# A change to a kernel

A Trainium2 kernel in raw Bass. Each change is traced through the code before it is run; then its result is given, and at the end why.

## The inputs

From the reference program:

~~~python
kernel_name = 'mk_adj_preln_d2_adj_512_bb5bd6'
~~~

The reference program's inputs, by name, type and shape:

~~~text
x: float32 [64, 256, 512]
adj: float32 [64, 256, 256]
L0_gnn_Wq_w: float32 [512, 512]
L0_gnn_Wq_b: float32 [512]
L0_gnn_Wk_w: float32 [512, 512]
L0_gnn_Wk_b: float32 [512]
L0_gnn_Wv_w: float32 [512, 512]
L0_gnn_Wv_b: float32 [512]
L1_gnn_W: float32 [512, 512]
L1_gnn_b: float32 [512]
~~~

## The kernel

This version passes the check below. Parts that the changes do not touch are left out, as marked.

~~~python
import concourse.bass as bass
from concourse import mybir
from contextlib import ExitStack
B, N, D = 64, 256, 512
P = 128
NT = N // P
DC = D // P
HD = D // 2
EPS = 1e-5
def gnn_program(nc, x, adj, wq, bq, wk, bk, wv, bv, w, b, out):
    fp32, f32r = mybir.dt.float32, mybir.dt.float32r
    ALU, ACT, AX = mybir.AluOpType, mybir.ActivationFunctionType, mybir.AxisListType
    ctx = ExitStack()
    with ctx:
        def sb(name, shape, dt=fp32):
            return ctx.enter_context(nc.sbuf_tensor(name, shape, dt))
        def sem(name):
            return ctx.enter_context(nc.semaphore(name))
        def sems(name, n=2):
            return [sem(f"{name}{k}") for k in range(n)]
        m_hi, m_lo = sb("m_hi", [P, DC, D], f32r), sb("m_lo", [P, DC, D], f32r)
        with nc.sbuf_tensor("wt", [P, 7, 2, HD + 2], fp32) as wt:
            pass
        wt_lo, wt_hi = sb("wt_lo", [P, 7, 2, HD + 2], f32r), sb("wt_hi", [P, 7, 2, HD + 2], f32r)
        c_cols = sb("c_cols", [P, 4, 2, 2])
        w_hi, w_lo = sb("w_hi", [P, DC, D], f32r), sb("w_lo", [P, DC, D], f32r)
        u_col = sb("u_col", [P, DC])
        bb_col = sb("bb_col", [P, 1])
        bv_row, b_row = sb("bv_row", [P, D]), sb("b_row", [P, D])
        ident = sb("ident", [P, P])
        ones = sb("ones", [P, P])
        minus_half = sb("minus_half", [P, NT])
        bq_col, bk_col = sb("bq_col", [P, DC]), sb("bk_col", [P, DC])
        c_part, u_part, bb_part, bb_out = sb("c_part", [P, D]), sb("u_part", [P, D]), sb("bb_part", [P, 1]), sb("bb_out", [P, DC])
        x_in = sb("x_in", [P, NT, D])
        adj_in = sb("adj_in", [P, NT, N])
        adj_blocks = sb("adj_blocks", [P, NT, N])
        dn_row = sb("dn_row", [P, N])
        dn_wide, dn_turned = sb("dn_wide", [P, 32]), sb("dn_turned", [P, 32])
        dn_dram = nc.dram_tensor("dn_scratch", (NT, P // 32, 32), fp32, kind="Internal").ap()
        h = sb("h", [P, NT, D])
        h_dram = nc.dram_tensor("h_scratch", (N, D), fp32, kind="Internal").ap()
        h_blocks, ht = sb("h_blocks", [P, DC, N]), sb("ht", [P, DC, N])
        ht_hi, ht_lo = sb("ht_hi", [P, DC, N], f32r), sb("ht_lo", [P, DC, N], f32r)
        with nc.sbuf_tensor("ht_sum", [P, 4, 2, P], fp32) as ht_sum:
            pass
        ht_sum_lo, ht_sum_hi = sb("ht_sum_lo", [P, 4, 2, P], f32r), sb("ht_sum_hi", [P, 4, 2, P], f32r)
        g_hi, g_lo = sb("g_hi", [P, DC, N], f32r), sb("g_lo", [P, DC, N], f32r)
        adjt = sb("adjt", [P, NT, N])
        e = sb("e", [P, NT, N])
        p = sb("p", [P, NT, N])
        p_hi, p_lo = sb("p_hi", [P, NT, N], f32r), sb("p_lo", [P, NT, N], f32r)
        with nc.sbuf_tensor("v", [P, NT, 2, HD + 2], fp32) as v:
# ... lines 54 to 57 left out
        xb = sb("xb", [P, NT, D])
        unused_x = sb("unused_x", [P, NT, D])
        hat_hi, hat_lo = sb("hat_hi", [P, NT, N], f32r), sb("hat_lo", [P, NT, N], f32r)
        h1_hi, h1_lo = sb("h1_hi", [P, NT, D], f32r), sb("h1_lo", [P, NT, D], f32r)
        z_hi, z_lo = sb("z_hi", [P, DC, N], f32r), sb("z_lo", [P, DC, N], f32r)
        late = sb("late", [P, 4, NT * D])
        wq_in = late[:, 0:2, :].rearrange("p a (c d) -> p (a c) d", d=D)
        wk_in = late[:, 2:4, :].rearrange("p a (c d) -> p (a c) d", d=D)
        x1, h1, x1b, y = (late[:, k, :].rearrange("p (t d) -> p t d", t=NT) for k in range(4))
        wv_in, w_in = sb("wv_in", [P, DC, D]), sb("w_in", [P, DC, D])
        adj_kept, unused_a = sb("adj_kept", [P, NT, N]), sb("unused_a", [P, NT, N])
        x_sum, neg_mean, x_square = sb("x_sum", [P, NT]), sb("neg_mean", [P, NT]), sb("x_square", [P, NT])
        st_1, mv_1 = sb("st_1", [P, NT, 6]), sb("mv_1", [P, NT, 2])
        ve_x, ve_1 = sb("ve_x", [P, NT]), sb("ve_1", [P, NT])
        rs_x, rs_1 = sb("rs_x", [P, NT]), sb("rs_1", [P, NT])
# ... lines 73 to 75 left out
        rsum, rsum1 = sb("rsum", [P, NT]), sb("rsum1", [P, NT])
# ... lines 77 to 79 left out
        ps = ctx.enter_context(nc.psum_tensor("ps", [P, 8, 512], fp32))
        G, Z, HT, O1 = 0, 2, 2, 4
        O = (6, 2)
        VA, VB, VC, VD = 4, 5, 6, 7
        W_BANKS = (0, 1, 4, 5)
        WV_BANKS = (6, 7, 2, 3)
        U_BANK = 6
        WARM_BANK = 7
        B11, T3, B21, B22, T1, T2, T4 = range(7)
        S1, S2, S3, S4 = range(4)
        V1, V2, V3, V4, V5, V6, V7 = range(7)
# ... lines 91 to 94 left out
        m_done, wvt_done, wvt_kept = sem("m_done"), sem("wvt_done"), sems("wvt_kept")
        m_hi_ready, m_lo_ready = sem("m_hi_ready"), sem("m_lo_ready")
        t_ready, wt_hi_ready, wt_lo_ready = sem("t_ready"), sem("wt_hi_ready"), sem("wt_lo_ready")
        c_cols_ready, c_cols_done = sem("c_cols_ready"), sem("c_cols_done")
# ... lines 99 to 101 left out
        x_loaded, adj_loaded, stored = sem("x_loaded"), sem("adj_loaded"), sem("stored")
        xb_loaded, h_stored, h_blocks_loaded = sem("xb_loaded"), sem("h_stored"), sem("h_blocks_loaded")
        ht_ready = sems("ht_ready")
        x_sum_ready, neg_mean_ready, x_square_ready = sem("x_sum_ready"), sem("neg_mean_ready"), sem("x_square_ready")
        ve_x_done, rs_x_done, ln_x_ready = sem("ve_x_done"), sem("rs_x_done"), sem("ln_x_ready")
# ... lines 107 to 109 left out
        h_ready = sems("h_ready")
        rsum_ready, rsum1_ready, dn_ready, d_ready = (
            sem("rsum_ready"), sem("rsum1_ready"), sem("dn_ready"), sem("d_ready"))
        blocks_loaded, adjt_ready = sem("blocks_loaded"), sem("adjt_ready")
        dn_turned_ready, dn_stored, dn_row_loaded = sem("dn_turned_ready"), sem("dn_stored"), sem("dn_row_loaded")
        ht_done, ht_hi_ready, ht_lo_ready = sems("ht_done"), sems("ht_hi_ready"), sems("ht_lo_ready")
        vk_ready = sems("vk_ready")
        g_done, g_hi_ready, g_lo_ready = sems("g_done"), sems("g_hi_ready"), sems("g_lo_ready")
        v_done, v_hi_ready, v_lo_ready = sems("v_done", 7), sems("v_hi_ready", 3), sems("v_lo_ready", 3)
# ... lines 119 to 130 left out
        s_sum_ready, sd_ready, x1b_ready = sem("s_sum_ready"), sem("sd_ready"), sems("x1b_ready")
        o1_done, y_ready = sems("o1_done"), sems("y_ready")
        block = ctx.enter_context(nc.Block())
        def load_blocks(sp, graph):
            rows = graph.rearrange("(i r t q j) -> q r t i j", i=N // 32, r=32, t=NT, q=P // 32, j=32)
# ... lines 136 to 145 left out
        def steps(eng, step):
            step(0, prev=False, main=False, ahead=True)
            step(1, prev=False, main=True, ahead=True)
            step(2, prev=True, main=True, ahead=True, older=False)
            with eng.Fori(3, B - 1) as this:
                step(this, prev=True, main=True, ahead=True)
            step(B - 1, prev=True, main=True, ahead=True, second=False)
            step(B, prev=True, main=True, ahead=False, second=False)
            step(B + 1, prev=True, main=False, ahead=False, second=False)
        @block.sync
        def _(sp):
            for o in range(DC):
                sp.dma_start(wk_in[:, o, :], wk[o * P:(o + 1) * P, :]).then_inc(wqk_loaded[o], 16)
            sp.dma_start(x_in[:], x[0].rearrange("(t p) d -> p t d", p=P)).then_inc(x_loaded, 16)
            sp.dma_start(wv_in[:], wv.rearrange("(c p) d -> p c d", p=P)).then_inc(wv_loaded, 16)
            sp.dma_start(adj_in[:], adj[0].rearrange("(t p) n -> p t n", p=P)).then_inc(adj_loaded, 16)
            sp.dma_start(xb[:], x[0].rearrange("(t p) d -> p t d", p=P)).then_inc(xb_loaded, 16)
# ... lines 163 to 168 stand in the diff
                    sp.wait_ge(rsum_ready, this)
                    sp.dma_start(adj_in[:], adj_next.rearrange("(t p n) -> p t n", p=P, n=N)).then_inc(adj_loaded, 16)
                if prev and ahead:
                    sp.wait_ge(h_ready[0], this + 1)
                    sp.wait_ge(h_ready[1], this + 1)
                    if older:
                        sp.wait_ge(h_blocks_loaded, (this - 2) * (16 * P // 32))
                    sp.dma_start(h_dram.rearrange("(t p) d -> p t d", p=P), h[:]).then_inc(h_stored, 16)
                if prev and ahead:
                    sp.wait_ge(h_stored, (this - 1) * 16)
# ... lines 179 to 195 stand in the diff
                        sp.wait_ge(dn_row_loaded, (this - 1) * 16)
                    for t in range(NT):
                        sp.dma_start(dn_dram[t], dn_turned[t::32, :]).then_inc(dn_stored, 16)
                    sp.wait_ge(dn_stored, this * (16 * NT))
                    if prev:
                        sp.wait_ge(s_sum_ready, this - 1)
                    sp.dma_start(dn_row[:], dn_dram.rearrange("t q c -> (t q c)").partition_broadcast(P)).then_inc(
                        dn_row_loaded, 16)
# ... lines 204 to 209 stand in the diff
                        sp.dma_start(out[this - 2, t * P:(t + 1) * P, :], y[:, t, :]).then_inc(stored, 16)
            steps(sp, step)
            sp.wait_ge(stored, B * 16 * NT)
        @block.gpsimd
        def _(pool):
            pool.memset(dn_wide[:], 0.0)
            pool.memset(ident[:], 0.0)
            pool.memset(minus_half[:], -0.5).then_inc(ident_zero, 1)
            pool.wait_ge(ident_zero, 1)
            pool.affine_select(out=ident[:], in_=ident[:], compare_op=ALU.not_equal, fill=1.0,
# ... lines 220 to 225 stand in the diff
                pool.wait_ge(ht_ready[1], this)
                pool.tensor_tensor(ht_sum[:, S1], a21, a22, ALU.add).then_inc(ht_sum_ready, 1)
                pool.tensor_tensor(ht_sum[:, S3], a11, a21, ALU.subtract).then_inc(ht_sum_ready, 1)
                pool.wait_ge(ht_sum_ready, 4 * this - 3)
                pool.tensor_tensor(ht_sum[:, S2], ht_sum[:, S1], a11, ALU.subtract).then_inc(ht_sum_ready, 1)
                pool.wait_ge(ht_sum_ready, 4 * this - 1)
                pool.tensor_tensor(ht_sum[:, S4], a12, ht_sum[:, S2], ALU.subtract).then_inc(ht_sum_ready, 1)
            def ht_sums_low(this):
                pool.wait_ge(ht_sum_ready, 4 * this)
                for k in range(2):
                    pair = slice(2 * k, 2 * k + 2)
                    pool.wait_ge(ht_sum_hi_ready, 2 * this - 1 + k)
                    pool.tensor_tensor(ht_sum_lo[:, pair], ht_sum[:, pair], ht_sum_hi[:, pair].bitcast(fp32),
                                       ALU.subtract).then_inc(ht_sum_lo_ready, 1)
            def step(this, prev, main, ahead, older=True, second=True):
                if prev:
                    pool.wait_ge(adjt_ready, this - 1)
                    pool.wait_ge(p_ready[1], this - 1)
                    if main:
                        pool.wait_ge(ht_lo_ready[1], this)
                    for t in range(NT):
# ... lines 247 to 258 stand in the diff
                    if prev:
                        pool.wait_ge(d_ready, this - 1)
                        pool.wait_ge(dn_turned_ready, this - 1)
                    pool.wait_ge(rsum_ready, this)
                    pool.tensor_tensor(rsum1[:], rsum[:], ones[:, 0:NT], ALU.add).then_inc(rsum1_ready, 1)
# ... lines 264 to 279 stand in the diff
                    pool.wait_ge(xb_loaded, this * 16)
# ... lines 281 to 289 stand in the diff
            act.dma_start(bq_col[:], bq.rearrange("(c p) -> p c", p=P),
                          allow_slow_non_contiguous=True).then_inc(columns_loaded, 16)
            act.dma_start(bk_col[:], bk.rearrange("(c p) -> p c", p=P),
                          allow_slow_non_contiguous=True).then_inc(columns_loaded, 16)
# ... lines 294 to 297 left out
            def m_high():
                for c in range(DC):
                    act.wait_ge(m_done, c + 1)
                    act.activation(m_hi[:, c, :], ps[:, W_BANKS[c], :], ACT.Copy).then_inc(m_hi_ready, 1)
            def wvt_keep():
                for c in range(2, DC):
                    act.wait_ge(wvt_done, c + 1)
# ... lines 305 to 310 stand in the diff
                    elif block in (B21, B22):
                        act.wait_ge(wvt_kept[1], 2)
# ... lines 313 to 321 stand in the diff
            def keep_p1(this):
                act.wait_ge(v_done[V1], this)
                act.activation(v_p1[:], ps[:, VA, 0:HD + 2], ACT.Copy).then_inc(v_p1_ready, 1)
            def keep_p5(this):
                act.wait_ge(v_done[V5], this)
                act.activation(v_p5[:], ps[:, VC, 0:HD], ACT.Copy).then_inc(v_p5_ready, 1)
            def ht_sums_high(this):
                for k in range(2):
                    pair = slice(2 * k, 2 * k + 2)
                    act.wait_ge(ht_sum_ready, 4 * this - 1 + k)
                    act.activation(ht_sum_hi[:, pair], ht_sum[:, pair], ACT.Copy).then_inc(ht_sum_hi_ready, 1)
            def g_high(j, this):
                act.wait_ge(g_done[j], this)
                for m in range(2 * j, 2 * j + 2):
                    last = act.activation(g_hi[:, m, :], ps[:, G + j, m % 2 * N:m % 2 * N + N],
                                          ACT.Identity, bias=u_col[:, m:m + 1])
                last.then_inc(g_hi_ready[j], 1)
            def layer_norm_x(this, prev, older):
                act.wait_ge(ln_x_ready, this + 1)
                if prev and older:
                    act.wait_ge(h_stored, (this - 2) * 16)
                for t in range(NT):
                    act.activation(h[:, t, :], x_in[:, t, :], ACT.Relu, scale=rs_x[:, t:t + 1],
                                   bias=nb_x[:, t:t + 1]).then_inc(h_ready[t], 1)
            def x_sums(graph):
                act.wait_ge(x_loaded, graph * 16)
                for t in range(NT):
                    last = act.activation(unused_x[:, t, :], x_in[:, t, :], ACT.Copy, accum_out=x_sum[:, t:t + 1])
                last.then_inc(x_sum_ready, 1)
            def x_squares(graph):
                act.wait_ge(neg_mean_ready, graph)
                for t in range(NT):
# ... lines 354 to 365 stand in the diff
                    hat_high(this - 1)
                if main:
                    if not prev:
                        act.wait_ge(u_ready, 1)
# ... lines 370 to 374 left out
                                       bias=nb_1[:, t:t + 1])
                        act.activation(h1_hi[:, t, :], x1[:, t, :], ACT.Relu, scale=sc_1[:, t:t + 1],
                                       bias=nb_1[:, t:t + 1]).then_inc(h1_ready[t], 1)
                if main:
# ... lines 379 to 396 stand in the diff
                                       ht[:, 2 * j:2 * j + 2, :].rearrange("p c n -> p (c n)"),
                                       ACT.Copy).then_inc(ht_hi_ready[j], 1)
                    m_high()
# ... lines 400 to 407 stand in the diff
                        act.activation(z_hi[:, 2 * j:2 * j + 2, :].rearrange("p c n -> p (c n)"),
                                       ps[:, Z + j, :], ACT.Copy).then_inc(z_hi_ready[j], 1)
                if main:
                    act.wait_ge(v21_ready, this)
# ... lines 412 to 423 stand in the diff
                if main and ahead:
                    for j in range(2):
                        if not prev:
                            act.wait_ge(ht_done[j], this + 1)
                            act.wait_ge(ht_sum_ready, 4 * this)
                            act.activation(ht[:, 2 * j:2 * j + 2, :].rearrange("p c n -> p (c n)"),
                                           ps[:, HT + j, :], ACT.Copy).then_inc(ht_ready[j], 1)
                        act.wait_ge(ht_ready[j], this + 1)
# ... lines 432 to 449 stand in the diff
            dve.memset(ones[:], 1.0).then_inc(consts_ready, 1)
            dve.wait_ge(consts_ready, 1)
            dve.tensor_copy(v_hi[:, :, 0, HD:HD + 2], ones[:, 0:2 * NT].rearrange("p (t a) -> p t a", t=NT))
            dve.tensor_scalar(v_lo[:, :, 0, HD:HD + 2], ones[:, 0:2 * NT].rearrange("p (t a) -> p t a", t=NT),
                              0.0, None, ALU.mult).then_inc(consts_ready, 1)
            dve.memset(c_cols[:], 0.0).then_inc(consts_ready, 1)
            dve.wait_ge(columns_loaded, 32)
            dve.tensor_tensor_reduce(out=bb_out[:], in0=bq_col[:], in1=bk_col[:], scale=1.0, scalar=0.0,
                                     op0=ALU.mult, op1=ALU.add, accum_out=bb_part[:]).then_inc(bb_part_ready, 1)
# ... lines 459 to 470 left out
            def m_low():
                for c in range(DC):
                    dve.wait_ge(m_hi_ready, c + 1)
                    dve.tensor_tensor(m_lo[:, c, :], ps[:, W_BANKS[c], :], m_hi[:, c, :].bitcast(fp32),
                                      ALU.subtract).then_inc(m_lo_ready, 1)
            def bias_products():
                dve.wait_ge(u_done, 1)
                dve.tensor_copy(u_col[:], ps[:, U_BANK, 0:DC])
                dve.tensor_copy(bb_col[:], ps[:, U_BANK, DC:DC + 1]).then_inc(u_ready, 1)
                c0, c1 = ps[:, U_BANK, DC + 1:DC + 3], ps[:, U_BANK, DC + 3:DC + 5]
                dve.wait_ge(consts_ready, 3)
                dve.tensor_copy(c_cols[:, 0, :, 0], c0).then_inc(c_cols_done, 1)
                dve.tensor_copy(c_cols[:, 1, :, 0], c1)
                dve.tensor_copy(c_cols[:, 2, :, 0], c0)
                dve.wait_ge(c_cols_done, 1)
                dve.tensor_tensor(c_cols[:, 3, :, 0], c1, c_cols[:, 0, :, 0], ALU.subtract).then_inc(c_cols_ready, 1)
# ... lines 487 to 492 stand in the diff
                dve.tensor_tensor(half(T3), half(B22), half(T3), ALU.subtract).then_inc(t_ready, 1)
# ... lines 494 to 509 stand in the diff
            def g_low(j, this):
                dve.wait_ge(g_hi_ready[j], this)
                for m in range(2 * j, 2 * j + 2):
                    last = dve.scalar_tensor_tensor(
                        g_lo[:, m, :], ps[:, G + j, m % 2 * N:m % 2 * N + N], u_col[:, m:m + 1],
                        g_hi[:, m, :].bitcast(fp32), ALU.add, ALU.subtract)
                last.then_inc(g_lo_ready[j], 1)
            def value_u2(this):
                dve.wait_ge(v_done[V6], this)
                dve.wait_ge(v_p1_ready, this)
                dve.tensor_tensor(v_u2[:], ps[:, VB, 0:HD + 2], v_p1[:], ALU.add).then_inc(v_u2_ready, 1)
            def value_u3(this):
                dve.wait_ge(v_done[V7], this)
                dve.tensor_tensor(v_u3[:], ps[:, VB, 0:HD + 2], v_p1[:], ALU.add).then_inc(v_u3_ready, 1)
            def value_sums(this):
                dve.wait_ge(v_done[V4], this)
# ... lines 526 to 529 left out
                dve.wait_ge(v_done[V3], this)
# ... lines 531 to 534 left out
            def value_low(this):
                dve.wait_ge(v_hi_ready[0], this)
                dve.tensor_tensor(v_lo[:, 0, 0, 0:HD], ps[:, VA, 0:HD], v_hi[:, 0, 0, 0:HD].bitcast(fp32),
                                  ALU.subtract).then_inc(v_lo_ready[0], 1)
# ... lines 539 to 541 left out
                dve.tensor_tensor(v_lo[:, 0, 1, 0:HD], v[:, 0, 1, 0:HD], v_hi[:, 0, 1, 0:HD].bitcast(fp32),
                                  ALU.subtract).then_inc(v_lo_ready[1], 1)
            def value_low_lower(this):
                dve.wait_ge(v_hi_ready[2], this)
                dve.tensor_tensor(v_lo[:, 1, :, 0:HD], v[:, 1, :, 0:HD], v_hi[:, 1, :, 0:HD].bitcast(fp32),
                                  ALU.subtract).then_inc(v_lo_ready[2], 1)
            def x_mean(graph):
                dve.wait_ge(x_sum_ready, graph)
                dve.tensor_scalar(neg_mean[:], x_sum[:], -1.0 / D, None, ALU.mult).then_inc(neg_mean_ready, 1)
            def x_variance(graph):
                dve.wait_ge(x_square_ready, graph)
                dve.tensor_scalar(ve_x[:], x_square[:], 1.0 / D, EPS, ALU.mult, ALU.add).then_inc(ve_x_done, 1)
            def x_shift(graph):
                dve.wait_ge(rs_x_done, graph)
                dve.wait_ge(neg_mean_ready, graph)
                dve.tensor_tensor(nb_x[:], neg_mean[:], rs_x[:], ALU.mult).then_inc(ln_x_ready, 1)
            def transpose_h(this):
                dve.wait_ge(h_blocks_loaded, (this - 1) * (16 * P // 32))
                dve.wait_ge(ht_sum_ready, 4 * this)
                for j in range(2):
                    dve.wait_ge(ht_hi_ready[j], this)
                    dve.wait_ge(ht_lo_ready[j], this)
                    dve.transpose(ht[:, 2 * j:2 * j + 2, :].rearrange("p c n -> p (c n)"),
                                  h_blocks[:, 2 * j:2 * j + 2, :].rearrange("p c n -> p (c n)")).then_inc(ht_ready[j], 1)
# ... lines 566 to 580 left out
            def p_low(this):
                for t in range(NT):
                    dve.wait_ge(p_hi_ready[t], this)
                    dve.tensor_tensor(p_lo[:, t, :], p[:, t, :], p_hi[:, t, :].bitcast(fp32),
                                      ALU.subtract).then_inc(p_lo_ready[t], 1)
            def step(this, prev, main, ahead, older=True, second=True):
                if prev:
                    dve.wait_ge(xb_ready, this - 1)
                    for t in range(NT):
# ... lines 590 to 595 left out
                        last = dve.bn_stats(st_1[:, t, :], x1[:, t, :])
                    last.then_inc(bn_1_done, 1)
                    if older:
# ... lines 599 to 602 left out
                    for t in range(NT):
                        last = dve.bn_aggr(mv_1[:, t, :], st_1[:, t, :])
                    last.then_inc(mv_1_done, 1)
# ... lines 606 to 619 left out
                    for t in range(NT):
                        dve.wait_ge(h1_ready[t], this - 1)
                        dve.tensor_tensor(h1_lo[:, t, :], h1[:, t, :], h1_hi[:, t, :].bitcast(fp32),
                                          ALU.subtract).then_inc(h1_lo_ready[t], 1)
# ... lines 624 to 635 left out
                if prev and ahead:
                    transpose_h(this)
                if ahead and not main:
                    x_mean(this + 1)
                    x_variance(this + 1)
                    x_shift(this + 1)
                    for j in range(2):
                        dve.wait_ge(ht_done[j], this + 1)
                        dve.tensor_copy(ht[:, 2 * j:2 * j + 2, :].rearrange("p c n -> p (c n)"),
                                        ps[:, HT + j, :]).then_inc(ht_ready[j], 1)
# ... lines 646 to 662 stand in the diff
                        dve.tensor_tensor(z_lo[:, 2 * j:2 * j + 2, :].rearrange("p c n -> p (c n)"),
                                          ps[:, Z + j, :],
                                          z_hi[:, 2 * j:2 * j + 2, :].rearrange("p c n -> p (c n)").bitcast(fp32),
# ... lines 666 to 675 stand in the diff
                    p_low(this)
                if main:
                    dve.wait_ge(dn_row_loaded, this * 16)
                    if prev:
                        dve.wait_ge(x1b_ready[1], this - 1)
                    for t in range(NT):
                        last = dve.tensor_tensor_reduce(
                            out=unused_a[:, t, :], in0=adj_kept[:, t, :], in1=dn_row[:], scale=1.0,
                            scalar=dn[:, t:t + 1], op0=ALU.mult, op1=ALU.add, accum_out=s_sum[:, t:t + 1])
                    last.then_inc(s_sum_ready, 1)
# ... lines 686 to 709 stand in the diff
                    for t in range(NT):
                        dve.wait_ge(o1_done[t], this - 1)
                        dve.wait_ge(x1b_ready[t], this - 1)
                        dve.scalar_tensor_tensor(y[:, t, :], ps[:, O1 + t, :], d[:, t:t + 1], x1b[:, t, :],
                                                 ALU.mult, ALU.add).then_inc(y_ready[t], 1)
            steps(dve, step)
        @block.tensor
        def _(pe):
# ... lines 718 to 730 left out
            def m_product(parts):
                for o in parts:
                    pe.wait_ge(wqk_loaded[o], 32)
                    for c in range(DC):
                        last = pe.matmul(ps[:, W_BANKS[c], :], wk_in[:, o, c * P:(c + 1) * P], wq_in[:, o, :],
                                         start=(o == 0), stop=(o == DC - 1))
                        if o == DC - 1:
                            last.then_inc(m_done, 1)
            def transpose_wv(parts):
                for c in parts:
                    for o in range(DC):
                        last = pe.transpose(ps[:, WV_BANKS[c], o * P:(o + 1) * P], wv_in[:, o, c * P:(c + 1) * P],
                                            ident[:])
                    last.then_inc(wvt_done, 1)
            def transpose_ht(this):
                pe.wait_ge(h_ready[0], this)
                pe.wait_ge(h_ready[1], this)
                for c in range(DC):
                    for t in range(NT):
                        last = pe.transpose(ps[:, HT + c // 2, c % 2 * N + t * P:c % 2 * N + (t + 1) * P],
                                            h[:, t, c * P:(c + 1) * P], ident[:])
                    if c % 2:
                        last.then_inc(ht_done[c // 2], 1)
            def bias_products():
                pe.wait_ge(parts_ready, DC)
                pe.wait_ge(bb_part_ready, 1)
                for m in range(DC):
                    pe.matmul(ps[:, U_BANK, m:m + 1], u_part[:, m * P:(m + 1) * P], ones[:, 0:1],
                              start=True, stop=True)
                pe.matmul(ps[:, U_BANK, DC:DC + 1], ones[:], bb_part[:], start=True, stop=True)
                for m in range(DC):
                    last = pe.matmul(ps[:, U_BANK, DC + 1 + m:DC + 2 + m], c_part[:, m * P:(m + 1) * P], ones[:, 0:1],
                                     start=True, stop=True)
                last.then_inc(u_done, 1)
            def value(k, bank, left, cols, block, width, first=True):
                product(ps[:, bank, 0:width], 2, left, cols,
                        (wt_hi[:, block, :, 0:width], wt_lo[:, block, :, 0:width]), first).then_inc(v_done[k], 1)
            def values(this, prev, older):
# ... lines 769 to 772 left out
                def weights_ready(k):
                    if not prev:
                        pe.wait_ge(wt_lo_ready, k)
                upper, lower, whole = slice(0, P), slice(P, 2 * P), slice(0, P)
# ... lines 777 to 795 stand in the diff
                    pe.wait_ge(ht_lo_ready[0], this)
                    pe.wait_ge(ht_lo_ready[1], this)
                    for m in range(DC):
                        cols = slice(m * P, (m + 1) * P)
                        last = product(ps[:, G + m // 2, m % 2 * N:m % 2 * N + N], DC,
                                       (m_hi, m_lo), cols, (ht_hi, ht_lo))
                        if m % 2:
                            last.then_inc(g_done[m // 2], 1)
                    values(this, prev, older)
                if prev:
                    pe.wait_ge(hat_lo_ready, this - 1)
                    pe.wait_ge(h1_lo_ready[1], this - 1)
                    for m in range(DC):
                        cols = slice(m * P, (m + 1) * P)
                        last = product(ps[:, Z + m // 2, m % 2 * N:m % 2 * N + N], NT,
                                       (h1_hi, h1_lo), cols, (hat_hi, hat_lo))
                        if m % 2:
                            last.then_inc(z_done[m // 2], 1)
                if main:
                    pe.wait_ge(g_lo_ready[1], this)
                    for t in range(NT):
                        cols = slice(t * P, (t + 1) * P)
                        product(ps[:, G + t, 0:N], DC,
                                (g_hi, g_lo), cols, (ht_hi, ht_lo)).then_inc(s_done[t], 1)
                if ahead and not main:
                    warm_up()
                    m_product(range(DC - 1))
                    pe.wait_ge(ident_ready, 1)
                    transpose_ht(this + 1)
# ... lines 825 to 832 stand in the diff
                    pe.wait_ge(m_lo_ready, DC)
                if main and ahead and not prev:
                    transpose_ht(this + 1)
                if prev:
# ... lines 837 to 845 left out
                if main:
# ... lines 847 to 849 left out
                    for part in v_lo_ready:
                        pe.wait_ge(part, this)
                    pe.wait_ge(v12_ready, this)
                    pe.wait_ge(v21_ready, this)
# ... lines 854 to 861 stand in the diff
                                           (v_hi[:, :, a, 0:width], v_lo[:, :, a, 0:width]))
                        last.then_inc(o_done[t], 1)
            steps(pe, step)
_INS = ["x", "adj", "L0_gnn_Wq_w", "L0_gnn_Wq_b", "L0_gnn_Wk_w", "L0_gnn_Wk_b", "L0_gnn_Wv_w", "L0_gnn_Wv_b",
        "L1_gnn_W", "L1_gnn_b"]
def kernel(**inputs):
# ... lines 868 to 877 left out
    out = nc.dram_tensor("out_dram", (B, N, D), _mybir.dt.float32, kind="ExternalOutput").ap()
# ... lines 879 to 881 left out
~~~

## The check

Each version is built for the chip and then run in the instruction-level simulator with its race detector on. The run must end, and the outputs must be finite and agree with the reference within bounds. A version can fail by a data race, a semaphore race, a deadlock, NaN or inf, wrong values, a read of memory that it has not written, or a refusal by the build. The simulator fills memory that was never written with NaN and refuses most reads of bytes that still belong to an earlier tile.

## Change 1, to the kernel above

~~~diff
--- before.py
+++ after.py
@@ -163,6 +163,9 @@
             load_blocks(sp, adj.rearrange("g n m -> (g n m)")[0:N * N])
             sp.dma_start(w_in[:], w.rearrange("(c p) d -> p c d", p=P)).then_inc(w_loaded, 16)
             adj_flat, x_flat = adj.rearrange("g n m -> (g n m)"), x.rearrange("g n d -> (g n d)")
+            def load_x(this):
+                x_second = x_flat[bass.ds(sp.snap((this + 1) * (N * D)), N * D)]
+                sp.dma_start(x_in[:], x_second.rearrange("(t p d) -> p t d", p=P, d=D)).then_inc(x_loaded, 16)
             def step(this, prev, main, ahead, older=True, second=True):
                 if main and ahead:
                     adj_next = adj_flat[bass.ds(sp.snap(this * (N * N)), N * N)]
@@ -179,17 +182,13 @@
                     if older:
                         sp.wait_ge(ht_ready[1], this)
                     load_h_blocks(sp)
-                if second:
-                    x_second = x_flat[bass.ds(sp.snap((this + 1) * (N * D)), N * D)]
-                    if not prev:
-                        sp.wait_ge(h_ready[0], this + 1)
-                        sp.wait_ge(h_ready[1], this + 1)
-                    sp.dma_start(x_in[:], x_second.rearrange("(t p d) -> p t d", p=P, d=D)).then_inc(x_loaded, 16)
                 if main and prev:
                     x_this = x_flat[bass.ds(sp.snap((this - 1) * (N * D)), N * D)]
                     sp.wait_ge(x1_ready[0], this - 1)
                     sp.wait_ge(x1_ready[1], this - 1)
                     sp.dma_start(xb[:], x_this.rearrange("(t p d) -> p t d", p=P, d=D)).then_inc(xb_loaded, 16)
+                if second and prev:
+                    load_x(this)
                 if main:
                     sp.wait_ge(dn_turned_ready, this)
                     if prev:
@@ -204,6 +203,10 @@
                 if main and ahead:
                     sp.wait_ge(adjt_ready, this)
                     load_blocks(sp, adj_next)
+                if second and not prev:
+                    sp.wait_ge(h_ready[0], this + 1)
+                    sp.wait_ge(h_ready[1], this + 1)
+                    load_x(this)
                 if prev:
                     for t in range(NT):
                         sp.wait_ge(y_ready[t], this - 1)
@@ -220,6 +223,9 @@
                                base=0, pattern=[[-1, P]], channel_multiplier=1).then_inc(ident_ready, 1)
             pool.wait_ge(consts_ready, 1)
             pool.wait_ge(ident_ready, 1)
+            def x_power(graph):
+                pool.wait_ge(ve_x_done, graph)
+                pool.tensor_tensor(rs_x[:], ve_x[:], minus_half[:], ALU.pow).then_inc(rs_x_done, 1)
             def ht_sums(this):
                 a11, a12, a21, a22 = (ht[:, 2 * i:2 * i + 2, t * P:(t + 1) * P] for t in range(NT) for i in range(2))
                 pool.wait_ge(ht_ready[0], this)
@@ -247,12 +253,12 @@
                         diagonal = adjt[:, t, t * P:(t + 1) * P]
                         last = pool.tensor_tensor(diagonal, diagonal, ident[:], ALU.add)
                     last.then_inc(hat_ready, 1)
+                    if main:
+                        ht_sums_low(this)
                     pool.wait_ge(hat_hi_ready, this - 1)
                     if older:
                         pool.wait_ge(z_done[1], this - 2)
                     pool.tensor_tensor(hat_lo[:], adjt[:], hat_hi[:].bitcast(fp32), ALU.subtract).then_inc(hat_lo_ready, 1)
-                    if main:
-                        ht_sums_low(this)
                     pool.wait_ge(ve_1_done, this - 1)
                     pool.tensor_tensor(rs_1[:], ve_1[:], minus_half[:], ALU.pow).then_inc(rs_1_done, 1)
                 if main:
@@ -264,16 +270,9 @@
                     pool.wait_ge(rsum1_ready, this)
                     pool.tensor_tensor(dn[:], rsum1[:], minus_half[:], ALU.pow).then_inc(dn_ready, 1)
                 if ahead and not main:
-                    pool.wait_ge(ve_x_done, this + 1)
-                    pool.tensor_tensor(rs_x[:], ve_x[:], minus_half[:], ALU.pow).then_inc(rs_x_done, 1)
+                    x_power(this + 1)
                     ht_sums(this + 1)
                     ht_sums_low(this + 1)
-                if main and ahead and prev:
-                    pool.wait_ge(v_done[V3], this)
-                    ht_sums(this + 1)
-                if second:
-                    pool.wait_ge(ve_x_done, this + 2)
-                    pool.tensor_tensor(rs_x[:], ve_x[:], minus_half[:], ALU.pow).then_inc(rs_x_done, 1)
                 if main:
                     if not prev:
                         pool.wait_ge(bias_rows_loaded, 32)
@@ -281,9 +280,13 @@
                     for t in range(NT):
                         last = pool.tensor_tensor(xb[:, t, :], xb[:, t, :], bv_row[:], ALU.add)
                     last.then_inc(xb_ready, 1)
-                if main and ahead and not prev:
+                if main and not prev:
+                    x_power(this + 1)
+                if main and ahead:
                     pool.wait_ge(v_done[V3], this)
                     ht_sums(this + 1)
+                if second and main:
+                    x_power(this + 2)
             steps(pool, step)
         @block.scalar
         def _(act):
@@ -305,6 +308,9 @@
                     act.activation(wt[:, B21:B21 + 2, c - 2, 0:HD], halves(ps[:, WV_BANKS[c], :]),
                                    ACT.Copy).then_inc(wvt_kept[1], 1)
             def wt_high():
+                act.wait_ge(c_cols_ready, 1)
+                act.activation(wt_hi[:, B11:B21 + 1:2, :, HD:HD + 2], c_cols[:, 0:2], ACT.Copy)
+                act.activation(wt_hi[:, T2:T4 + 1, :, HD:HD + 2], c_cols[:, 2:4], ACT.Copy).then_inc(wt_hi_ready, 1)
                 for block in (B11, T2, T1, T4, B21, T3, B22):
                     if block == B11:
                         act.wait_ge(wvt_kept[0], 2)
@@ -313,9 +319,6 @@
                     else:
                         act.wait_ge(t_ready, {T1: 1, T2: 2, T3: 3, T4: 4}[block])
                     act.activation(wt_hi[:, block, :, 0:HD], wt[:, block, :, 0:HD], ACT.Copy).then_inc(wt_hi_ready, 1)
-                act.wait_ge(c_cols_ready, 1)
-                act.activation(wt_hi[:, B11:B21 + 1:2, :, HD:HD + 2], c_cols[:, 0:2], ACT.Copy)
-                act.activation(wt_hi[:, T2:T4 + 1, :, HD:HD + 2], c_cols[:, 2:4], ACT.Copy).then_inc(wt_hi_ready, 1)
             def w_high():
                 act.wait_ge(w_loaded, 16)
                 act.activation(w_hi[:], w_in[:], ACT.Copy).then_inc(w_hi_ready, 1)
@@ -354,12 +357,23 @@
                     last = act.activation(unused_x[:, t, :], x_in[:, t, :], ACT.Square, bias=neg_mean[:, t:t + 1],
                                           accum_out=x_square[:, t:t + 1])
                 last.then_inc(x_square_ready, 1)
+            def keep_adjacency(graph, main=False):
+                act.wait_ge(adj_loaded, graph * 16)
+                if main:
+                    act.wait_ge(sd_ready, graph - 1)
+                for t in range(NT):
+                    last = act.activation(adj_kept[:, t, :], adj_in[:, t, :], ACT.Copy,
+                                          accum_out=rsum[:, t:t + 1])
+                last.then_inc(rsum_ready, 1)
             def hat_high(this):
                 act.wait_ge(hat_ready, this)
                 act.activation(hat_hi[:], adjt[:], ACT.Copy).then_inc(hat_hi_ready, 1)
             def step(this, prev, main, ahead, older=True, second=True):
-                if main and ahead:
+                if main and ahead and prev:
                     layer_norm_x(this, prev, older)
+                    ht_sums_high(this)
+                if ahead and prev:
+                    keep_adjacency(this, True)
                 if prev:
                     if older:
                         act.wait_ge(z_done[1], this - 2)
@@ -379,18 +393,19 @@
                     keep_p1(this)
                     g_high(1, this)
                     keep_p5(this)
-                    if second:
-                        x_sums(this + 2)
+                    if not prev:
+                        x_sums(this + 1)
                     act.wait_ge(v_done[V2], this)
                     act.activation(v_hi[:, 0, 0, 0:HD], ps[:, VA, 0:HD], ACT.Copy).then_inc(v_hi_ready[0], 1)
-                    if second:
-                        x_squares(this + 2)
+                    if not prev:
+                        x_squares(this + 1)
                     act.wait_ge(v12_ready, this)
                     act.activation(v_hi[:, 0, 1, 0:HD], v[:, 0, 1, 0:HD], ACT.Copy).then_inc(v_hi_ready[1], 1)
                 if ahead and not main:
                     x_sums(this + 1)
                     x_squares(this + 1)
                     layer_norm_x(this, prev, older)
+                    keep_adjacency(this + 1)
                     for j in range(2):
                         act.wait_ge(ht_ready[j], this + 1)
                         act.activation(ht_hi[:, 2 * j:2 * j + 2, :].rearrange("p c n -> p (c n)"),
@@ -400,8 +415,7 @@
                     wvt_keep()
                     ht_sums_high(this + 1)
                     wt_high()
-                    x_sums(this + 2)
-                    x_squares(this + 2)
+                    w_high()
                 if prev:
                     for j in range(2):
                         act.wait_ge(z_done[j], this - 1)
@@ -412,12 +426,16 @@
                     act.wait_ge(v22_ready, this)
                     act.activation(v_hi[:, 1, :, 0:HD], v[:, 1, :, 0:HD], ACT.Copy).then_inc(v_hi_ready[2], 1)
                     for t in range(NT):
-                        if ahead and prev and t:
-                            ht_sums_high(this + 1)
+                        if t and not prev:
+                            layer_norm_x(this, prev, older)
+                        if t and second and prev:
+                            x_sums(this + 2)
                         act.wait_ge(s_done[t], this)
                         act.wait_ge(vk_ready[t], this)
                         act.activation(e[:, t, :], ps[:, G + t, 0:N], ACT.Exp,
                                        bias=vk[:, t:t + 1]).then_inc(e_ready[t], 1)
+                    if second and prev:
+                        x_squares(this + 2)
                     for t in range(NT):
                         act.wait_ge(p_ready[t], this)
                         act.activation(p_hi[:, t, :], p[:, t, :], ACT.Copy).then_inc(p_hi_ready[t], 1)
@@ -432,18 +450,9 @@
                         act.activation(ht_hi[:, 2 * j:2 * j + 2, :].rearrange("p c n -> p (c n)"),
                                        ht[:, 2 * j:2 * j + 2, :].rearrange("p c n -> p (c n)"),
                                        ACT.Copy).then_inc(ht_hi_ready[j], 1)
-                    if not prev:
-                        ht_sums_high(this + 1)
-                if ahead:
-                    act.wait_ge(adj_loaded, (this + 1) * 16)
-                    if main:
-                        act.wait_ge(sd_ready, this)
-                    for t in range(NT):
-                        last = act.activation(adj_kept[:, t, :], adj_in[:, t, :], ACT.Copy,
-                                              accum_out=rsum[:, t:t + 1])
-                    last.then_inc(rsum_ready, 1)
                 if main and not prev:
-                    w_high()
+                    x_sums(this + 2)
+                    x_squares(this + 2)
             steps(act, step)
         @block.vector
         def _(dve):
@@ -487,6 +496,9 @@
             def wt_sums():
                 def half(block):
                     return wt[:, block, :, 0:HD]
+                dve.wait_ge(wvt_kept[0], 2)
+                dve.tensor_tensor(half(T1), half(T3), half(B11), ALU.subtract).then_inc(t_ready, 1)
+                bias_products()
                 dve.wait_ge(wvt_kept[1], 2)
                 dve.wait_ge(t_ready, 1)
                 dve.tensor_tensor(half(T2), half(B22), half(T1), ALU.subtract).then_inc(t_ready, 1)
@@ -494,16 +506,16 @@
                 dve.wait_ge(t_ready, 2)
                 dve.tensor_tensor(half(T4), half(B21), half(T2), ALU.subtract).then_inc(t_ready, 1)
             def wt_low():
-                dve.wait_ge(t_ready, 4)
-                for k, block in enumerate((B11, T2, T1, T4, B21, T3, B22)):
-                    dve.wait_ge(wt_hi_ready, k + 1)
-                    dve.tensor_tensor(wt_lo[:, block, :, 0:HD], wt[:, block, :, 0:HD],
-                                      wt_hi[:, block, :, 0:HD].bitcast(fp32), ALU.subtract).then_inc(wt_lo_ready, 1)
-                dve.wait_ge(wt_hi_ready, 8)
+                dve.wait_ge(wt_hi_ready, 1)
                 dve.tensor_tensor(wt_lo[:, B11:B21 + 1:2, :, HD:HD + 2], c_cols[:, 0:2],
                                   wt_hi[:, B11:B21 + 1:2, :, HD:HD + 2].bitcast(fp32), ALU.subtract)
                 dve.tensor_tensor(wt_lo[:, T2:T4 + 1, :, HD:HD + 2], c_cols[:, 2:4],
                                   wt_hi[:, T2:T4 + 1, :, HD:HD + 2].bitcast(fp32), ALU.subtract).then_inc(wt_lo_ready, 1)
+                dve.wait_ge(t_ready, 4)
+                for k, block in enumerate((B11, T2, T1, T4, B21, T3, B22)):
+                    dve.wait_ge(wt_hi_ready, k + 2)
+                    dve.tensor_tensor(wt_lo[:, block, :, 0:HD], wt[:, block, :, 0:HD],
+                                      wt_hi[:, block, :, 0:HD].bitcast(fp32), ALU.subtract).then_inc(wt_lo_ready, 1)
             def w_low():
                 dve.wait_ge(w_hi_ready, 1)
                 dve.tensor_tensor(w_lo[:], w_in[:], w_hi[:].bitcast(fp32), ALU.subtract).then_inc(w_lo_ready, 1)
@@ -646,17 +658,14 @@
                     for c in range(2):
                         dve.wait_ge(wvt_done, c + 1)
                         dve.tensor_copy(wt[:, B11:B11 + 2, c, 0:HD], halves(ps[:, WV_BANKS[c], :])).then_inc(wvt_kept[0], 1)
-                    dve.wait_ge(wvt_kept[0], 2)
-                    dve.tensor_tensor(wt[:, T1, :, 0:HD], wt[:, T3, :, 0:HD], wt[:, B11, :, 0:HD],
-                                      ALU.subtract).then_inc(t_ready, 1)
-                if main:
+                if main:
+                    if not prev:
+                        x_mean(this + 1)
                     value_u3(this)
-                    if second:
-                        x_mean(this + 2)
                     value_sums(this)
                     value_low(this)
-                    if second:
-                        x_variance(this + 2)
+                    if not prev:
+                        x_variance(this + 1)
                 if prev:
                     for j in range(2):
                         dve.wait_ge(z_hi_ready[j], this - 1)
@@ -666,10 +675,12 @@
                                           ALU.subtract).then_inc(z_lo_ready[j], 1)
                 if main:
                     value_low_lower(this)
-                    if second:
-                        x_shift(this + 2)
+                    if not prev:
+                        x_shift(this + 1)
                     dve.wait_ge(adjt_ready, this)
                     for t in range(NT):
+                        if t and second and prev:
+                            x_mean(this + 2)
                         dve.wait_ge(e_ready[t], this)
                         dve.tensor_tensor(p[:, t, :], e[:, t, :], adjt[:, t, :], ALU.mult).then_inc(p_ready[t], 1)
                 if main and not prev:
@@ -686,24 +697,28 @@
                     dve.wait_ge(s_sum_ready, this)
                     dve.tensor_tensor(sd[:], s_sum[:], dn[:], ALU.mult).then_inc(sd_ready, 1)
                 if main and prev:
+                    if second:
+                        x_variance(this + 2)
                     p_low(this)
+                    if second:
+                        x_shift(this + 2)
                 if ahead:
                     for j in range(2):
                         dve.wait_ge(ht_hi_ready[j], this + 1)
                         dve.tensor_tensor(ht_lo[:, 2 * j:2 * j + 2, :].rearrange("p c n -> p (c n)"),
-                                          ht[:, 2 * j:2 * j + 2, :].rearrange("p c n -> p (c n)"),
+                                          ht[:, 2 * j:2 * j + 2, :].rearrange("p c n -> p (c n)") if prev
+                                          else ps[:, HT + j, :],
                                           ht_hi[:, 2 * j:2 * j + 2, :].rearrange("p c n -> p (c n)").bitcast(fp32),
                                           ALU.subtract).then_inc(ht_lo_ready[j], 1)
                     if not main:
                         m_low()
-                        bias_products()
                         wt_sums()
                         wt_low()
+                    elif not prev:
+                        w_low()
                         x_mean(this + 2)
                         x_variance(this + 2)
                         x_shift(this + 2)
-                    elif not prev:
-                        w_low()
                 if prev:
                     if older:
                         dve.wait_ge(stored, (this - 2) * (16 * NT))
@@ -777,19 +792,25 @@
                 if prev and older:
                     pe.wait_ge(y_ready[0], this - 2)
                     pe.wait_ge(y_ready[1], this - 2)
-                weights_ready(8)
+                weights_ready(2)
                 value(V1, VA, ht_rows(0), upper, B11, HD + 2)
                 pe.wait_ge(ht_sum_lo_ready, 2 * this)
+                weights_ready(3)
                 value(V6, VB, sums(S2), whole, T2, HD + 2)
                 if prev:
                     pe.wait_ge(x1_ready[0], this - 1)
+                weights_ready(4)
                 value(V5, VC, sums(S1), whole, T1, HD)
+                weights_ready(5)
                 value(V4, VD, ht_rows(1), lower, T4, HD + 2)
                 pe.wait_ge(v_p1_ready, this)
+                weights_ready(6)
                 value(V2, VA, ht_rows(1), upper, B21, HD + 2, first=False)
                 pe.wait_ge(v_u2_ready, this)
+                weights_ready(7)
                 value(V7, VB, sums(S3), whole, T3, HD, first=False)
                 pe.wait_ge(v_p5_ready, this)
+                weights_ready(8)
                 value(V3, VC, sums(S4), whole, B22, HD, first=False)
             def step(this, prev, main, ahead, older=True, second=True):
                 if main:
@@ -825,8 +846,8 @@
                     pe.wait_ge(wv_loaded, 16)
                     transpose_wv(range(2))
                     m_product(range(DC - 1, DC))
-                    pe.wait_ge(ht_ready[0], this + 1)
-                    pe.wait_ge(ht_ready[1], this + 1)
+                    pe.wait_ge(ht_lo_ready[0], this + 1)
+                    pe.wait_ge(ht_lo_ready[1], this + 1)
                     transpose_wv(range(2, DC))
                     pe.wait_ge(wvt_kept[0], 2)
                     bias_products()
@@ -854,8 +875,8 @@
                     pe.wait_ge(vk_ready[1], this)
                     for t in range(NT):
                         if ahead and not prev and t:
-                            pe.wait_ge(ht_ready[0], this + 1)
-                            pe.wait_ge(ht_ready[1], this + 1)
+                            pe.wait_ge(ht_lo_ready[0], this + 1)
+                            pe.wait_ge(ht_lo_ready[1], this + 1)
                         cols = slice(t * P, (t + 1) * P)
                         for a, width in enumerate((HD + 2, HD)):
                             last = product(ps[:, O[t] + a, 0:width], NT, (p_hi, p_lo), cols,
~~~

### Trace

1. Inventory, in the diff's order.
- sync: `load_x(this)` replaces the inline x_in load. With `prev` it follows the xb load; without `prev` it follows `load_blocks`, with the `h_ready` waits.
- gpsimd: `x_power`; `ht_sums_low` moves ahead of the `hat_hi_ready` wait; order of `ht_sums` and rs_x powers.
- scalar: `wt_high` does the c_cols columns first; `keep_adjacency` is new; `layer_norm_x`, `ht_sums_high`, x_sums/x_squares and `w_high` move.
- vector: `wt_sums` takes T1 and `bias_products`; `wt_low` does columns first; ht_lo reads PSUM banks 2 and 3 when not `prev`; the x_* calls move.
- tensor: `weights_ready` is staged 2..8; `ht_ready` waits become `ht_lo_ready`.

2. x_in. With `prev`, is x_in overwritten before it has been read? The sync queue has already passed `sp.wait_ge(h_ready[0], this + 1)` and the same for [1], under `prev and ahead`. Every `second` step with `prev` is also `ahead`, so the LayerNorm read is done. Steps 0 and 1 wait explicitly inside `if second and not prev`. That closes it.

3. Statistics count. Step 0 does graph 1 and `layer_norm_x(0)`. Step 1 does x_sums(2), x_shift(2), then `layer_norm_x(1)` between the two exponentials. After that, load_x(1) brings x_loaded to 48 and x_sums(3) follows. Step 2 waits `ln_x_ready` 3, which x_shift(3) at the end of step 1 gives. A middle step, this = 5, makes graph 7, and step 6 waits for 7.
 Could x_power(7) overwrite rs_x while ScalarE still reads it? h_ready orders load_x, then x_sums, x_mean, x_squares, x_variance and ve_x_done. The chain contains the reader's own increment.

4. Step 1 cycles. VectorE waits in x_mean(2) for x_sum_ready 2. ScalarE reaches x_sums(2) after keep_p5, which needs only V5. x_shift(2) needs x_power(2), which on gpsimd follows dn and xb and precedes the `v_done[V3]` wait. The t = 1 exponential waits on `layer_norm_x(1)`, which needs x_shift(2), and that precedes VectorE's `e_ready` waits. No cycle appears.

5. Weight tables. wt was released before wt_lo was allocated with the same shape; may wt_lo columns be written early? If the two share bytes, the early writes touch only HD:HD+2, while wt data lies in 0:HD. The 0:HD writes still wait `t_ready` 4 and their own `wt_hi_ready` k + 2. The counts are columns 1, B11 2, T2 3, T1 4, T4 5, B21 6, T3 7, B22 8. Tensor waits 2 for V1 (B11), 3 for V6 (T2), 4 for V5 (T1), 5 for V4 (T4), 6 for V2, 7 for V7 and 8 for V3. All match.
 T1 = T3 − B11 is formed once `wvt_kept[0]` is 2, before slot T3 is rewritten. c_cols_ready comes from `bias_products`, called before VectorE's first `wt_hi_ready` wait, so ScalarE's first wait in `wt_high` is met.

6. PSUM banks 2 and 3 in step 0. Can `transpose_wv(range(2, DC))` overwrite them while VectorE reads them for ht_lo? The tensor queue now waits `ht_lo_ready` 1 on both halves. Does that wait form a cycle? VectorE needs ht_hi_ready from ScalarE and wvt_done 2, which `transpose_wv(range(2))` has already given. `m_product(range(DC - 1, DC))` is also issued before the wait. No cycle. In step 1 the t = 1 output product into bank 2 waits `ht_lo_ready` 2, with the reads before it. The subtraction has one PSUM and one SBUF input, which the Trainium skill (PSUM) permits.

7. `ht_sums_high` counts, trip by trip. The new calls are step 0, `ht_sums_high(this + 1)`, graph 1; and `if main and ahead and prev:` with `ht_sums_high(this)`. Step 1 has `prev` false and makes none. Step 2 makes graph 2, the loop 3..B−2 makes those graphs, and step B−1 = 63 makes graph 63. Step B = 64 is called with `ahead=False`, so the guard is false.
 Does any other line make graph 64? The call `ht_sums_high(this + 1)` under `ahead and prev and t`, which at step 63 made graph 64, is removed, and so is the one under `if not prev`. Before the change the printed calls made graphs 1, 2, 3..64 exactly once each, so the left-out lines need hold none.
 The total of `ht_sum_hi_ready` is therefore 2 × 63 = 126.

8. The consumer. At step 64 gpsimd has `prev` and `main`, so `ht_sums_low(64)` runs. It first waits `ht_sum_ready` 256, which ht_sums(64) in step 63 supplies under `main and ahead`. It then waits `ht_sum_hi_ready, 2 * this - 1 + k` = 127 at k = 0. The value stops at 126. ScalarE, the only printed incrementer, has no such call in steps 64 and 65. Tensor's `pe.wait_ge(ht_sum_lo_ready, 2 * this)` = 128 also stays unmet at 126.

9. `keep_adjacency`, same count. Step 0 makes graph 1. `if ahead and prev: keep_adjacency(this, True)` makes 2..63. Step 64 has `ahead` false, so graph 64 is not made; the old block made `this + 1` = 64 at step 63 and is deleted. gpsimd's `pool.wait_ge(rsum_ready, this)` in the `main` part of step 64 needs 64 and would see 63. This is a second unmet wait, behind the first on the same queue. Do the deferred calls behave before that? At step 2, adj_loaded 32 follows rsum_ready 1, and sd_ready 1 comes from step 1, so they do.

10. Could a race be met earlier? Moving `ht_sums_low` up keeps its waits. The next ht_sums still waits `v_done[V3]`, the last value product using the sums. Overwriting adj_kept waits `sd_ready` graph − 1, which follows VectorE's read of it. Neither gives a race.

11. Weighing. Steps 0 to 63 close on the printed lines. In step 64, gpsimd waits for 127 on a semaphore that ends at 126 on every schedule, with tensor held at `ht_sum_lo_ready` 128. The missing rsum for graph 64 is a further certain hang behind it. The output stores for the last graph cannot come, and sync's final `stored` wait stays unmet. The forecast is a deadlock in the drain step.

Verdict before the run: it deadlocks (chance of passing: 4 in 100).

### Result

The version deadlocked.

~~~text
DeadlockException: Deadlock detected!
simulate(): machine quiescent with 54 timeline(s) still parked — deadlock:
  core 0 I-1347: parked on SemWait { wait: SyncWait { sync_type: semaphore, id: 215, ant_name: Some("hat_lo_ready"), wait_mode: sem_ge_imm, wait_value: Some(63), wait_reg: None }, receive_overhead_ns: 11 }
  core 0 I-231: parked on SemWait { wait: SyncWait { sync_type: semaphore, id: 156, ant_name: Some("dn_turned_ready"), wait_mode: sem_ge_imm, wait_value: Some(64), wait_reg: None }, receive_overhead_ns: 0 }
  core 0 I-2409: parked on SemWait { wait: SyncWait { sync_type: semaphore, id: 195, ant_name: Some("ht_sum_lo_ready"), wait_mode: sem_ge_imm, wait_value: Some(128), wait_reg: None }, receive_overhead_ns: 29 }
~~~

## Trying a fix

Steps 7 to 9 found this fault. The message's `ht_sum_lo_ready` 128 is tensor's V6 wait in step 64; sync's `dn_turned_ready` 64 lies behind the missing `rsum_ready`. The `hat_lo_ready` 63 product now follows gpsimd's stuck `ht_sums_low(64)`. Both ScalarE calls need `main and prev`.

~~~diff
--- before.py
+++ after.py
@@ -372,6 +372,6 @@
                 if main and ahead and prev:
                     layer_norm_x(this, prev, older)
+                if main and prev:
                     ht_sums_high(this)
-                if ahead and prev:
                     keep_adjacency(this, True)
                 if prev:
~~~

Step 64 now makes `ht_sum_hi_ready` 128 and `rsum_ready` 64, while step 65 stays out because `main` is false. Their inputs exist: `ht_sum_ready` 256, `adj_loaded` 1024 and `sd_ready` 63 all come from step 63 or before. `layer_norm_x` keeps its `ahead` guard, so no graph 65 is awaited. The remaining risk is a race or a wrong value that the hang hid, chiefly in the left-out lines. Chance of passing: 88 in 100.

The patched version passed the check.

The run confirms that step 64 now gets its sums and its row sums and that no race or wrong value lay behind the hang; the patched version was not run on a chip. The patch cures the fault and keeps the deferred calls; it writes no new wait into the code and gives up no part of the change. Placing `dn_turned_ready` behind `rsum_ready` rests on left-out VectorE lines. In the failing run gpsimd had not reached its `rsum_ready` wait: it was held in `ht_sums_low(64)`, which comes before the `dn` power in its queue. The printed messages therefore do not show the missing row sums as a hang of their own; that second shortage follows from the code. The two guards were not tested apart.

## Why change 1 failed

The deciding rule is the counting in the code: a wait above the highest count that a semaphore reaches never passes. Before the change, ScalarE made graph `this + 1` under `ahead`, so step 63 had already supplied what the drain step 64 consumes. The rule holds for both moved calls. A chip would hang too, since the Trainium skill's page on hangs names unsatisfiable semaphore waits as a cause.

The trace in hindsight. Steps 7 and 8 decided it, and step 9 found the second fault under the same guard mistake. The wait for 127 in step 8 is not among the printed ids but follows from the code. Repairing step 8 alone was not run. Step 11 names the last graph's stores; graph 63's are held too, because its `z` product needs `hat_lo_ready` 63. The doubts closed in steps 2 to 6 and 10 concern code that the patched version keeps, and the simulator accepted it. Step 7 counted around the left-out lines and did not rest on them.

To carry over. When a producer call moves from making graph `this + 1` in one step to graph `this` in the next, recheck its guard at the last peeled step in which the consumer runs: here `ahead` had to become `main`, and the highest count must reach the consumer's last wait.
